# A change to a kernel

A Trainium2 kernel in raw Bass. Each change is traced through the code before it is run; then its result is given, and at the end why.

## The inputs

From the reference program:

~~~python
kernel_name = 'mk_dlrm_tower_d1_rec_r8_2ba5e7'
~~~

The reference program's inputs, by name, type and shape:

~~~text
dense_ctx: float32 [512, 16]
ids: int32 [512, 39]
tbl_0: float32 [1000, 16]
tbl_1: float32 [125000, 16]
tbl_2: float32 [1000, 16]
tbl_3: float32 [125000, 16]
tbl_4: float32 [12500, 16]
tbl_5: float32 [1000, 16]
tbl_6: float32 [125000, 16]
tbl_7: float32 [12500, 16]
tbl_8: float32 [1250, 16]
tbl_9: float32 [12500, 16]
tbl_10: float32 [125000, 16]
tbl_11: float32 [125000, 16]
tbl_12: float32 [12500, 16]
tbl_13: float32 [125000, 16]
tbl_14: float32 [1000, 16]
tbl_15: float32 [12500, 16]
tbl_16: float32 [1250, 16]
tbl_17: float32 [12500, 16]
tbl_18: float32 [1250, 16]
tbl_19: float32 [125000, 16]
tbl_20: float32 [1250, 16]
tbl_21: float32 [125000, 16]
tbl_22: float32 [125000, 16]
tbl_23: float32 [12500, 16]
tbl_24: float32 [125000, 16]
tbl_25: float32 [1250, 16]
tbl_26: float32 [1000, 16]
tbl_27: float32 [12500, 16]
tbl_28: float32 [125000, 16]
tbl_29: float32 [1250, 16]
tbl_30: float32 [125000, 16]
tbl_31: float32 [12500, 16]
tbl_32: float32 [1250, 16]
tbl_33: float32 [1250, 16]
tbl_34: float32 [1250, 16]
tbl_35: float32 [1000, 16]
tbl_36: float32 [1000, 16]
tbl_37: float32 [1000, 16]
tbl_38: float32 [125000, 16]
W_top1: float32 [272, 512]
b_top1: float32 [512]
W_top2: float32 [512, 256]
b_top2: float32 [256]
W_top3: float32 [256, 1]
L0_rec_W0: float32 [1, 1521, 128]
L0_rec_W1: float32 [1, 4992, 128]
~~~

## The kernel

This version passes the check below. Parts that the changes do not touch are left out, as marked.

~~~python
from contextlib import ExitStack
import numpy as np
import concourse.bass as bass
from concourse import mybir
ALU = mybir.AluOpType
ACT = mybir.ActivationFunctionType
F32 = mybir.dt.float32
F32R = mybir.dt.float32r
BF16 = mybir.dt.bfloat16
I32 = mybir.dt.int32
P = 128
FIELDS = 39
DIM = 16
BATCH = 512
HALF = 20
UNIT = 64
UNITS = BATCH // UNIT
BLOCK = 32
BLOCKS = BATCH // BLOCK
GROUP = 128
GROUPS = BATCH // GROUP
COLS = BLOCK * DIM
SUB = P // DIM
SUBS = BLOCK // SUB
WIDE = FIELDS + 1
TILES = 6
LEFT = FIELDS * (FIELDS + 1) // 2 - TILES * P
QUAD = 32
H1, H2 = 512, 256
def first_of_pair():
    return [p % FIELDS for p in range(P)]
def pair_tiles():
    first = first_of_pair()
# ... lines 34 to 38 left out
        open_fields.sort(key=lambda i: (need[i], i))
# ... lines 40 to 50 left out
    for _ in range(TILES):
        tiles.append([partners[i].pop() for i in first])
    return tiles
def part_row(field, part):
    return 64 * (field // HALF) + part * HALF + field % HALF
def selections():
# ... lines 57 to 59 left out
    for n, fields in enumerate(tiles):
# ... lines 61 to 68 left out
        for part in range(3):
# ... lines 70 to 72 left out
    first, none = first_of_pair(), FIELDS * FIELDS
    ij = np.full((TILES + 1, P), none)
    ji = np.full((TILES + 1, P), none)
    for t, second in enumerate(pair_tiles()):
        for p, (i, j) in enumerate(zip(first, second)):
            ij[t, p] = i * FIELDS + j
            if i != j:
                ji[t, p] = j * FIELDS + i
    for quadrant in range(4):
        for i in range(LEFT):
            ij[TILES, QUAD * quadrant + i] = i * FIELDS + i
    return ij, ji
def build(nc, table, ids, w0_ij, w0_ji, w1, sel, back, ident, dense, wt1, bt1, wt2, bt2, wt3, out):
    ctx = ExitStack()
    with ctx:
        def sb(name, shape, dt=F32):
            return ctx.enter_context(nc.sbuf_tensor(name, shape, dt))
        def bank(name, shape=(P, COLS), dt=F32):
            return ctx.enter_context(nc.psum_tensor(name, list(shape), dt))
        def sem(name):
            return ctx.enter_context(nc.semaphore(name))
        NPROD, NPART = 4, 6
        WARM_AFTER, WARM = 12, 26
        ids_sb = sb("ids_sb", [P, UNITS + 1, HALF], I32)
        rows = sb("rows", [P, UNITS, HALF], I32)
        gathered = sb("gathered", [P, 2, HALF, DIM])
        rest = sb("rest", [P, HALF, DIM])
        parts = sb("parts", [P, 2, DIM, 64], BF16)
        turned = sb("turned", [P, 2, UNIT * DIM], BF16)
        sel_f = sb("sel_f", [P, TILES + 2, P])
        sel_sb = sb("sel_sb", [P, TILES + 2, P], BF16)
# ... lines 104 to 111 left out
        first = sb("first", [P, 2, COLS])
# ... lines 113 to 117 left out
        x1 = sb("x1", [P, COLS])
        turned_hi = sb("turned_hi", [P, 2, SUBS, P], F32R)
        turned_lo = sb("turned_lo", [P, 2, SUBS, P], F32R)
        columns = sb("columns", [P, 2, UNIT // SUB, 2, WIDE], F32R)
        diag = sb("diag", [P, 2, SUBS, 2, SUB * WIDE], F32R)
        dots = sb("dots", [P, 2, WIDE, GROUP])
        w1_sb = sb("w1_sb", [P, FIELDS, P])
        dense_sb = sb("dense_sb", [P, GROUPS, DIM])
        dense_t = sb("dense_t", [DIM, BATCH])
        wt1_sb = sb("wt1_sb", [P, 2, H1])
        wtd_sb = sb("wtd_sb", [DIM, H1])
# ... lines 129 to 132 left out
        z2 = sb("z2", [P, GROUP])
# ... lines 134 to 138 left out
        sums = [bank(f"sums{i}") for i in range(2)]
        ring = [bank(f"ring{i}") for i in range(2)]
        tower = bank("tower")
# ... lines 142 to 144 left out
        w1_in = sem("w1_in")
        ring_low = sem("ring_low")
        tower_in = sem("tower_in")
        ready = sem("ready")
        zeroed = sem("zeroed")
        rows_ready = sem("rows_ready")
        nearly_in = sem("nearly_in")
# ... lines 152 to 154 left out
        ring_full = sem("ring_full")
        ring_drained = sem("ring_drained")
# ... lines 157 to 165 left out
        square_used = sem("square_used")
        sums_stored = sem("sums_stored")
        diag_in = [sem(f"diag_in{i}") for i in range(2)]
        tower_full = sem("tower_full")
        tower_drained = sem("tower_drained")
        stored = sem("stored")
        LATE = 1
        steps = [0, 1, 2, 3, "S", 4, 5]
        copy_order = [("first", 0), ("second", 0, 0), ("second", 0, 1), ("second", 0, 2)]
        copies_before = {}
        for k in range(BLOCKS):
            late = k == LATE
            for step, new in ((0, [("second", k, 3)]),
                              (1, [("squares", k), ("second", k, 4)]),
                              (2, [("first", k + 1)] * (not late) + [("second", k, 5)]),
                              (3, [("second", k + 1, 0)] * (not late)),
                              (4, [("first", k + 1), ("second", k + 1, 0)] if late else [("second", k + 1, 1)]),
                              (5, [("second", k + 1, 1)] * late + [("second", k + 1, 2)])):
                copies_before[k, step] = [x for x in new if x[1] < BLOCKS]
                copy_order += copies_before[k, step]
        copy_no = {what: n for n, what in enumerate(copy_order)}
        ring_order = [("dense", 0), ("field", 0, 0), ("field", 0, 1), ("columns", 0)]
        ring_after = {}
        for k in range(BLOCKS + 1):
            late = k == LATE
            fields, columns_of = [("field", k // 2 + 1, 0), ("field", k // 2 + 1, 1)], [("columns", k // 2 + 1)]
            for step, new in ((0, fields * (not late)),
                              (1, [("x1", k - 1)]),
                              (3, [("dot", k - 1, 0)]),
                              ("S", [("dot", k - 1, 1)] + fields * late),
                              (4, [("dot", k - 1, 2)] + columns_of * (not late)),
                              (5, [("dot", k - 1, 3)] + columns_of * late)):
                ring_after[k, step] = [x for x in new if (k > 0 if x[0] in ("x1", "dot") else k % 2 and k < BLOCKS - 1)]
                ring_order += ring_after[k, step]
        ring_no = {what: n for n, what in enumerate(ring_order)}
        low_no = {what: n for n, what in enumerate(x for x in ring_order if x[0] in ("columns", "x1"))}
        NMLP = 4
        tower_fills, tower_stores, spread = {}, {}, {}
        for g in range(GROUPS - 1):
            k = 4 * (g + 1)
            spread[g] = 3 if g == GROUPS - 2 else 2
            fills, stores = (((2, 4), (3, 1), (3, 4), (4, 1)), ((3, 0), (3, 2), (3, 5), (4, 2)))
            if g < GROUPS - 2:
                fills, stores = (((3, 4), (4, 0), (4, 3), (4, 5)), ((3, 5), (4, 2), (4, 4), (4, 5)))
            for n, (dk, step) in enumerate(fills):
                tower_fills[k + dk, step] = (g, n)
            for n, (dk, step) in enumerate(stores):
                tower_stores[k + dk, step] = (g, n)
        def by_sub(of):
            return of[:, 0:UNIT // SUB * WIDE].rearrange("p (s i) -> p s i", i=WIDE)
        block = ctx.enter_context(nc.Block())
        @block.sync
        def _(sp):
            sp.dma_start(ids_sb[:], ids).then_inc(ids_in, 16)
            sp.dma_start(sel_f[:], sel).then_inc(sel_in, 16)
            sp.dma_start(back_f[:], back).then_inc(sel_in, 16)
            sp.dma_start(ident_f[:], ident).then_inc(sel_in, 16)
            sp.dma_start(w0a[:], w0_ij).then_inc(w0_in, 16)
            sp.dma_start(w0b[:], w0_ji).then_inc(w0_in, 16)
            sp.dma_start(dense_sb[:], dense.rearrange("(g b) d -> b g d", b=GROUP)).then_inc(tower_in, 16)
            sp.dma_start(wt1_sb[:], wt1[0:2 * P, :].rearrange("(k p) n -> p k n", p=P)).then_inc(tower_in, 16)
            sp.dma_start(wtd_sb[:], wt1[2 * P:2 * P + DIM, :]).then_inc(tower_in, 16)
            sp.dma_start(wt2_sb[:], wt2.rearrange("(k p) n -> p k n", p=P)).then_inc(tower_in, 16)
            sp.dma_start(wt3_sb[:], wt3).then_inc(tower_in, 16)
            sp.dma_start(bt1_sb[:], bt1).then_inc(tower_in, 16)
            sp.dma_start(bt2_sb[:], bt2).then_inc(tower_in, 16)
            sp.dma_start(w1_sb[:], w1.rearrange("(i j) h -> j i h", i=FIELDS)).then_inc(w1_in, 16)
            sp.wait_ge(zeroed, 4)
            for k in range(BLOCKS):
                u, s0 = k // 2, SUBS * (k % 2)
                sp.wait_ge(ring_low, low_no["columns", u] + 1)
                if k >= 2:
                    sp.wait_ge(ring_full, ring_no["dot", k - 2, SUBS - 1] + 1)
                for b in range(SUB):
                    sp.dma_start(diag[DIM * b:DIM * b + DIM, k % 2, :, :, WIDE * b:WIDE * b + WIDE].bitcast(F32),
                                 columns[DIM * b:DIM * b + DIM, u % 2, s0:s0 + SUBS, :, :].bitcast(F32))\
                        .then_inc(diag_in[k % 2], 16)
            sp.wait_ge(tower_drained, NMLP * GROUPS)
            sp.dma_start(out.rearrange("b o -> o b"), y[:]).then_inc(stored, 16)
            sp.wait_ge(stored, 16)
        @block.gpsimd
        def _(pool):
            pool.memset(gathered[64:P, :, HALF - 1, :], 0.0).then_inc(zeroed, 1)
            pool.wait_ge(zeroed, 1)
            pool.memset(columns[:, :, :, 0, FIELDS:WIDE].bitcast(F32), 1.0).then_inc(zeroed, 1)
            pool.wait_ge(zeroed, 2)
            pool.memset(columns[:, :, :, 1, FIELDS:WIDE].bitcast(F32), 0.0).then_inc(zeroed, 1)
            pool.wait_ge(zeroed, 3)
            pool.memset(diag[:].bitcast(F32), 0.0).then_inc(zeroed, 1)
            pool.wait_ge(rows_ready, 1)
            for u in range(UNITS):
                if u >= 2:
                    pool.wait_ge(parts_ready, u - 1)
                for q in range(HALF):
                    n = P if HALF + q < FIELDS else UNIT
                    pool.indirect_dma_start(
                        gathered[0:n, u % 2, q, :], None, table,
                        bass.IndirectOffsetOnAxis(ap=rows[0:n, u, q:q + 1], axis=0)).then_inc(unit_in[u % 2], 16)
                    if (u, q) == (0, WARM_AFTER):
                        pool.memset(mark[:], 0.0).then_inc(nearly_in, 1)
        @block.vector
        def _(dve):
# ... lines 268 to 286 left out
            def split(u, step):
                g = gathered[:, u % 2, :, :].rearrange("p q d -> p d q")
                r = rest[:].rearrange("p q d -> p d q")
                high, middle, low = (parts[:, u % 2, :, HALF * n:HALF * n + HALF] for n in range(3))
                if step == 0:
                    dve.wait_ge(unit_in[u % 2], 16 * HALF * (u // 2 + 1))
                    if u == 0:
                        dve.wait_ge(zeroed, 1)
                    if u >= 2:
                        dve.wait_ge(ring_full, ring_no["field", u - 2, 1] + 1)
                    nc.vector.tensor_copy(high, g).then_inc(rest_step, 1)
                if step == 1:
                    dve.wait_ge(rest_step, 3 * u + 1)
                    nc.vector.tensor_tensor(r, g, high, ALU.subtract).then_inc(rest_step, 1)
                if step == 2:
                    dve.wait_ge(rest_step, 3 * u + 2)
                    nc.vector.tensor_copy(middle, r).then_inc(rest_step, 1)
                if step == 3:
                    dve.wait_ge(rest_step, 3 * u + 3)
                    nc.vector.tensor_tensor(low, r, middle, ALU.subtract).then_inc(parts_ready, 1)
            def product(m):
                k, t = divmod(m, TILES)
                n = copy_no["second", k, t]
                dve.wait_ge(first_ready, k + 1)
                dve.wait_ge(copied, n + 1)
                if m >= NPROD:
                    dve.wait_ge(lo_ready, m - NPROD + 1)
                nc.vector.tensor_tensor(prod[:, m % NPROD, :], first[:, k % 2, :], copies[n % 3][:], ALU.mult)\
                    .then_inc(prod_ready, 1)
            def low(m):
                dve.wait_ge(hi_ready, m + 1)
                if m >= NPART:
                    dve.wait_ge(tile_used, m - NPART + 1)
                nc.vector.tensor_tensor(prod_lo[:, m % NPART, :], prod[:, m % NPROD, :],
                                        prod_hi[:, m % NPART, :], ALU.subtract).then_inc(lo_ready, 1)
            def square_low(k):
                dve.wait_ge(square_hi, k + 1)
                half = square_parts[64:P, k % 2, :]
                nc.vector.tensor_tensor(half, square[64:P, k % 2, :], half, ALU.subtract).then_inc(square_ready, 1)
            def columns_low(u):
                n = ring_no["columns", u]
                dve.wait_ge(ring_drained, n + 1)
                if u >= 2:
                    dve.wait_ge(diag_in[1], 16 * SUB * (u - 1))
                nc.vector.tensor_tensor(columns[:, u % 2, :, 1, 0:FIELDS], by_sub(ring[n % 2])[:, :, 0:FIELDS],
                                        columns[:, u % 2, :, 0, 0:FIELDS], ALU.subtract).then_inc(ring_low, 1)
            def turned_low(k):
                n = ring_no["x1", k]
                dve.wait_ge(ring_drained, n + 1)
                if k >= 2:
                    dve.wait_ge(ring_full, ring_no["dot", k - 2, SUBS - 1] + 1)
                nc.vector.tensor_tensor(turned_lo[:, k % 2, :, :], ring[n % 2][:].rearrange("p (s h) -> p s h", h=P),
                                        turned_hi[:, k % 2, :, :], ALU.subtract).then_inc(ring_low, 1)
            def after(k, step):
                for what in ring_after.get((k, step), []):
                    if what[0] == "columns":
                        columns_low(what[1])
                    if what[0] == "x1":
                        turned_low(what[1])
            for step in range(4):
                split(0, step)
            columns_low(0)
            before = None
            product(0)
            product(1)
            for k in range(BLOCKS):
                for step in steps:
                    if step == "S":
                        square_low(k)
                    else:
                        m = TILES * k + step
                        if m + 2 < TILES * BLOCKS:
                            product(m + 2)
                        low(m)
                        if k == LATE and step in (1, 2):
                            split(1, 2 * (step - 1))
                            split(1, 2 * (step - 1) + 1)
                        if k % 2 == 0 and 0 < k < BLOCKS - 2 and step >= 4:
                            split(k // 2 + 1, 2 * (step - 4))
                            split(k // 2 + 1, 2 * (step - 4) + 1)
                    if before:
                        after(*before)
                    before = (k, step)
            after(*before)
            for step in steps:
                after(BLOCKS, step)
        @block.scalar
        def _(act):
            def store_field(u, half):
                n = ring_no["field", u, half]
                act.wait_ge(ring_full, n + 1)
                p0 = 64 * half
                if u >= 2 and half == 0:
                    act.wait_ge(copied, max(copy_no["second", 2 * u - 3, TILES - 1], copy_no["squares", 2 * u - 3]) + 1)
                    act.wait_ge(ring_full, ring_no["columns", u - 2] + 1)
                src = ring[n % 2][:].bitcast(BF16)[p0:p0 + 64, :].rearrange("p (d b) -> p b d", d=DIM)
                nc.scalar.copy(turned[p0:p0 + 64, u % 2, :].rearrange("p (b d) -> p b d", d=DIM), src)\
                    .then_inc(ring_drained, 1)
            def store_columns(u):
                n = ring_no["columns", u]
                act.wait_ge(ring_full, n + 1)
                if u >= 2:
                    act.wait_ge(diag_in[1], 16 * SUB * (u - 1))
                nc.scalar.copy(columns[:, u % 2, :, 0, 0:FIELDS], by_sub(ring[n % 2])[:, :, 0:FIELDS])\
                    .then_inc(ring_drained, 1)
            def store_first(k):
                n = copy_no["first", k]
                act.wait_ge(copied, n + 1)
                if k >= 2:
                    act.wait_ge(prod_ready, TILES * (k - 1))
                nc.scalar.copy(first[:, k % 2, :], copies[n % 3][:]).then_inc(first_ready, 1)
            def high(m):
                act.wait_ge(prod_ready, m + 1)
                if m >= NPART:
                    act.wait_ge(tile_used, m - NPART + 1)
                    act.wait_ge(lo_ready, m - NPART + 1)
                nc.scalar.copy(prod_hi[:, m % NPART, :], prod[:, m % NPROD, :]).then_inc(hi_ready, 1)
            def square_both(k):
                n = copy_no["squares", k]
                act.wait_ge(copied, n + 1)
                if k >= 2:
                    act.wait_ge(square_ready, k - 1)
                    act.wait_ge(square_used, k - 1)
                nc.scalar.activation(square[:, k % 2, :], copies[n % 3][:], ACT.Square).then_inc(squared, 1)
                act.wait_ge(squared, k + 1)
                nc.scalar.copy(square_parts[:, k % 2, :], square[:, k % 2, :]).then_inc(square_hi, 1)
            def store_x1(k):
                act.wait_ge(tile_used, TILES * (k + 1))
                if k:
                    act.wait_ge(ring_full, ring_no["x1", k - 1] + 1)
                nc.scalar.copy(x1[:], sums[k % 2][:]).then_inc(sums_stored, 1)
            def store_turned(k):
                n = ring_no["x1", k]
                act.wait_ge(ring_full, n + 1)
                if k >= 2:
                    act.wait_ge(ring_full, ring_no["dot", k - 2, SUBS - 1] + 1)
                nc.scalar.copy(turned_hi[:, k % 2, :, :], ring[n % 2][:].rearrange("p (s h) -> p s h", h=P))\
                    .then_inc(ring_drained, 1)
            def store_dots(k, s):
                n = ring_no["dot", k, s]
                g, at = divmod(k * BLOCK + s * SUB, GROUP)
                act.wait_ge(ring_full, n + 1)
                if g >= 2 and at == 0:
                    act.wait_ge(tower_full, NMLP * (g - 2) + 2)
                nc.scalar.copy(dots[:, g % 2, :, at:at + SUB].rearrange("p i b -> p b i"),
                               ring[n % 2][:, 0:SUB * WIDE].rearrange("p (b i) -> p b i", i=WIDE))\
                    .then_inc(ring_drained, 1)
            def tower_step(g, step):
                act.wait_ge(tower_full, NMLP * g + step + 1)
                if step == 0:
                    last = nc.scalar.copy(z2[:], tower[:, 0:GROUP])
                if step == 1:
                    for n in range(H1 // P):
                        last = nc.scalar.activation(h1[:, n, :], tower[:, GROUP * n:GROUP * n + GROUP], ACT.Relu,
                                                    bias=bt1_sb[:, n:n + 1])
                if step == 2:
                    for n in range(H2 // P):
                        last = nc.scalar.activation(h2[:, n, :], tower[:, GROUP * n:GROUP * n + GROUP], ACT.Relu,
                                                    bias=bt2_sb[:, n:n + 1])
                if step == 3:
                    last = nc.scalar.copy(y[:, GROUP * g:GROUP * g + GROUP], tower[0:1, 0:GROUP])
                last.then_inc(tower_drained, 1)
            act.wait_ge(ring_full, 1)
            nc.scalar.copy(dense_t[:], ring[0][0:DIM, :]).then_inc(ring_drained, 1)
            store_field(0, 0)
            store_field(0, 1)
            store_first(0)
            store_columns(0)
            def after(k, step):
                if step == 5 and k < BLOCKS:
                    store_x1(k)
                for what in copies_before.get((k, step), []):
                    if what[0] == "first" and k != LATE:
                        store_first(what[1])
                    if what[0] == "squares":
                        square_both(what[1])
                for what in ring_after[k, step] if (k, step) in ring_after else []:
                    {"field": store_field, "columns": store_columns, "x1": store_turned, "dot": store_dots}[what[0]](*what[1:])
                if (k, step) == (LATE, "S"):
                    store_first(k + 1)
                if (k, step) in tower_stores:
                    tower_step(*tower_stores[k, step])
            high(0)
            high(1)
            for k in range(BLOCKS):
                for step in steps:
                    if step != "S" and TILES * k + step + 2 < TILES * BLOCKS:
                        high(TILES * k + step + 2)
                    after(k, step)
            for step in steps:
                after(BLOCKS, step)
            for step in range(NMLP):
                tower_step(GROUPS - 1, step)
        @block.tensor
        def _(pe):
            def free_ring(n):
                if n >= 2:
                    was = ring_order[n - 2]
                    if was in low_no:
                        pe.wait_ge(ring_low, low_no[was] + 1)
                    else:
                        pe.wait_ge(ring_drained, n - 1)
            def turn_dense():
                pe.wait_ge(tower_in, 16 * 7)
                pe.wait_ge(ready, 4)
                for g in range(GROUPS):
                    mm = pe.transpose(ring[0][0:DIM, GROUP * g:GROUP * g + GROUP], dense_sb[:, g, :], ident_f[:])
                mm.then_inc(ring_full, 1)
            def turn_fields(u, half):
                n = ring_no["field", u, half]
                pe.wait_ge(parts_ready, u + 1)
                free_ring(n)
                p0 = 64 * half
                to = ring[n % 2][:].bitcast(BF16)
                for d in range(DIM):
                    mm = pe.transpose(to[p0:p0 + 64, UNIT * d:UNIT * d + UNIT], parts[p0:p0 + 64, u % 2, d, :],
                                      ident_b[p0:p0 + 64, p0:p0 + 64])
                mm.then_inc(ring_full, 1)
            def fields_by_column(u):
                pe.wait_ge(ring_drained, ring_no["field", u, 1] + 1)
                n = ring_no["columns", u]
                free_ring(n)
                for s in range(UNIT // SUB):
                    mm = pe.matmul(ring[n % 2][:, WIDE * s:WIDE * s + WIDE], turned[:, u % 2, P * s:P * s + P], back_sb[:],
                                   start=True, stop=True)
                mm.then_inc(ring_full, 1)
            def copy_rows(what):
                n = copy_no[what]
                kind, k = what[0:2]
                e = {"first": 0, "second": 1 + what[-1], "squares": TILES + 1}[kind]
                if kind == "first":
                    pe.wait_ge(ring_drained, ring_no["field", k // 2, 1] + 1)
                if n >= 3:
                    was = copy_order[n - 3]
                    if was[0] == "first":
                        pe.wait_ge(first_ready, was[1] + 1)
                    elif was[0] == "second":
                        pe.wait_ge(prod_ready, TILES * was[1] + was[2] + 1)
                    else:
                        pe.wait_ge(squared, was[1] + 1)
                at = COLS * (k % 2)
                pe.matmul(copies[n % 3][:], sel_sb[:, e, :], turned[:, k // 2 % 2, at:at + COLS],
                          start=True, stop=True).then_inc(copied, 1)
            def add_tile(k, t):
                m = TILES * k + t
                if t == 0 and k >= 2:
                    pe.wait_ge(sums_stored, k - 1)
                pe.wait_ge(lo_ready, m + 1)
                hi, lo = prod_hi[:, m % NPART, :], prod_lo[:, m % NPART, :]
                to = sums[k % 2][:]
                pe.matmul(to, w0_hi[:, t, :], hi, start=(t == 0), stop=False)
                pe.matmul(to, w0_hi[:, t, :], lo, start=False, stop=False)
                pe.matmul(to, w0_lo[:, t, :], hi, start=False, stop=(t == TILES - 1)).then_inc(tile_used, 1)
            def add_squares(k):
                pe.wait_ge(square_ready, k + 1)
                pe.matmul(sums[k % 2][:], w0_hi[:, TILES, :], square_parts[:, k % 2, :], start=False, stop=False)\
                    .then_inc(square_used, 1)
            def turn_x1(k):
                pe.wait_ge(sums_stored, k + 1)
                n = ring_no["x1", k]
                free_ring(n)
                for s in range(SUBS):
                    mm = pe.transpose(ring[n % 2][:, P * s:P * s + P], x1[:, P * s:P * s + P], ident_f[:])
                mm.then_inc(ring_full, 1)
            def dot(k, s):
                n = ring_no["dot", k, s]
                pe.wait_ge(ring_low, low_no["x1", k] + 1)
                pe.wait_ge(diag_in[k % 2], 16 * SUB * (k // 2 + 1))
                free_ring(n)
                to = ring[n % 2][:, 0:SUB * WIDE]
                hi, lo = turned_hi[:, k % 2, s, :], turned_lo[:, k % 2, s, :]
                pe.matmul(to, hi, diag[:, k % 2, s, 0, :], start=True, stop=False)
                pe.matmul(to, hi, diag[:, k % 2, s, 1, :], start=False, stop=False)
                pe.matmul(to, lo, diag[:, k % 2, s, 0, :], start=False, stop=True).then_inc(ring_full, 1)
            def second_layer(g, i0, i1):
                for i in range(i0, min(i1, FIELDS)):
                    if i == 0:
                        pe.wait_ge(w1_in, 16)
                        if g:
                            pe.wait_ge(tower_drained, NMLP * g)
                        pe.wait_ge(ring_drained, ring_no["dot", 4 * g + 3, SUBS - 1] + 1)
                    mm = pe.matmul(tower[:, 0:GROUP], w1_sb[:, i, :], dots[:, g % 2, i, :],
                                   start=(i == 0), stop=(i == FIELDS - 1))
                    if i == FIELDS - 1:
                        mm.then_inc(tower_full, 1)
            def tower_step(g, step):
                pe.wait_ge(tower_drained, NMLP * g + step)
                if step == 1:
                    if g == 0:
                        pe.wait_ge(ring_drained, 1)
                    for n in range(H1 // P):
                        to, cols = tower[:, GROUP * n:GROUP * n + GROUP], slice(P * n, P * n + P)
                        pe.matmul(to, wt1_sb[:, 0, cols], dots[:, g % 2, FIELDS, :], start=True, stop=False)
                        pe.matmul(to, wt1_sb[:, 1, cols], z2[:], start=False, stop=False)
                        mm = pe.matmul(to, wtd_sb[:, cols], dense_t[:, GROUP * g:GROUP * g + GROUP],
                                       start=False, stop=True)
                if step == 2:
                    for n in range(H2 // P):
                        for j in range(H1 // P):
                            mm = pe.matmul(tower[:, GROUP * n:GROUP * n + GROUP], wt2_sb[:, j, P * n:P * n + P],
                                           h1[:, j, :], start=(j == 0), stop=(j == H1 // P - 1))
                if step == 3:
                    for j in range(H2 // P):
                        mm = pe.matmul(tower[0:1, 0:GROUP], wt3_sb[:, j:j + 1], h2[:, j, :],
                                       start=(j == 0), stop=(j == H2 // P - 1))
                mm.then_inc(tower_full, 1)
            turn_dense()
            pe.wait_ge(nearly_in, 1)
            for _ in range(WARM):
                pe.matmul(tower[:], sel_sb[:, 0, :], sel_sb[:, 0:COLS // P, :], start=True, stop=True)
            turn_fields(0, 0)
            turn_fields(0, 1)
            for what in copy_order[:4]:
                copy_rows(what)
            fields_by_column(0)
            pe.wait_ge(ready, 9)
            fill = {"field": turn_fields, "columns": fields_by_column, "x1": turn_x1, "dot": dot}
            for k in range(BLOCKS + 1):
                g, kk = divmod(k, GROUP // BLOCK)
                for n, step in enumerate(steps):
                    for what in copies_before.get((k, step), []):
                        copy_rows(what)
                    if k < BLOCKS:
                        if step == "S":
                            add_squares(k)
                        else:
                            add_tile(k, step)
                    for what in ring_after.get((k, step), []):
                        fill[what[0]](*what[1:])
                    if g and kk and k < BLOCKS:
                        at = spread[g - 1] * (len(steps) * (kk - 1) + n)
                        second_layer(g - 1, at, at + spread[g - 1])
                    if tower_fills.get((k, step), (0, 0))[1]:
                        tower_step(*tower_fills[k, step])
            second_layer(GROUPS - 1, 0, FIELDS)
            for step in (1, 2, 3):
                tower_step(GROUPS - 1, step)
def kernel(dense_ctx, ids, W_top1, b_top1, W_top2, b_top2, W_top3, L0_rec_W0, L0_rec_W1, **tables):
    import concourse.bacc as bacc
    from concourse.bass_utils import run_bass_kernel_spmd
    tabs = [np.asarray(tables[f"tbl_{i}"]) for i in range(FIELDS)]
    starts = np.cumsum([0] + [t.shape[0] for t in tabs])[:FIELDS]
    indices = np.zeros((2, UNIT, UNITS + 1, HALF), np.int32)
    for f, n in ((0, HALF), (1, FIELDS - HALF)):
        of = np.asarray(ids)[:, HALF * f:HALF * f + n]
        indices[f, :, :UNITS, :n] = of.reshape(UNITS, UNIT, n).transpose(1, 0, 2)
        indices[f, :, UNITS, :n] = starts[HALF * f:HALF * f + n]
    sel, back = selections()
    ij, ji = pair_rows()
    w0 = np.concatenate([np.asarray(L0_rec_W0)[0], np.zeros((1, P), np.float32)])
    arrays = {
        "table": np.concatenate(tabs),
        "ids": indices.reshape(P, UNITS + 1, HALF),
        "w0_ij": np.ascontiguousarray(w0[ij.T]),
        "w0_ji": np.ascontiguousarray(w0[ji.T]),
        "w1": np.asarray(L0_rec_W1)[0],
        "sel": sel,
        "back": back,
        "ident": np.eye(P, dtype=np.float32),
        "dense": np.asarray(dense_ctx),
        "wt1": np.asarray(W_top1),
        "bt1": np.ascontiguousarray(np.asarray(b_top1).reshape(-1, P).T),
        "wt2": np.asarray(W_top2),
        "bt2": np.ascontiguousarray(np.asarray(b_top2).reshape(-1, P).T),
        "wt3": np.ascontiguousarray(np.asarray(W_top3).reshape(-1, P).T),
    }
    nc = bacc.Bacc("TRN2", target_bir_lowering=False, num_devices=1)
    args = {n: nc.dram_tensor(n, a.shape, mybir.dt.from_np(a.dtype), kind="ExternalInput").ap() for n, a in arrays.items()}
    out = nc.dram_tensor("out", (BATCH, 1), F32, kind="ExternalOutput").ap()
    build(nc, **args, out=out)
    return run_bass_kernel_spmd(nc, [arrays], core_ids=[0]).results[0]["out"]
~~~

## The check

Each version is built for the chip and then run in the instruction-level simulator with its race detector on. The run must end, and the outputs must be finite and agree with the reference within bounds. A version can fail by a data race, a semaphore race, a deadlock, NaN or inf, wrong values, a read of memory that it has not written, or a refusal by the build. The simulator fills memory that was never written with NaN and refuses most reads of bytes that still belong to an earlier tile. The race detector takes semaphore waits and drains, with what follows from them, as order. Queue order serves between TensorE's matmuls and transposes, except in the row-tile case below; on another engine it does not order a compute instruction's write after an earlier compute instruction's read, whatever the distance. It also counts as data races, when nothing orders them, two engines on one PSUM bank and 32-partition quadrant, reads included; two matmuls from different row tiles of one tiling mode into one bank and quadrant; and two Pool instructions in which different Q7 cores both read or both write the same 16 partitions, the cores being counted from each operand's start partition. A wait on an engine's compute instruction covers its earlier compute instructions. Most reads of SBUF or PSUM bytes last written under another tensor's name are refused, padding included.

## Change 1, to the kernel above

~~~diff
--- before.py
+++ after.py
@@ -82,6 +82,81 @@
         for i in range(LEFT):
             ij[TILES, QUAD * quadrant + i] = i * FIELDS + i
     return ij, ji
+NMLP = 4
+STEPS = TILES + 1
+PRM = dict(SPOS=4, D=3, DS=3, DA=4, CL=5, CR=0.5, X=1, D0=3, DD=1, F=7, C=2.4, FG=0.1, HA=2, FA=0.4, SA=3, XS=0.3,
+           EA=0.0, PA=2, LA=0, QA=0.2, TL=1.0, CO=1.0, SP=10.0, SD=0.5, Z0=7.2, ZR=2.0, T1=30.0, T2=31.5, T3=33.0, ET=1.0,
+           ZL=3.0, TG=2.0, NPROD=4, NPART=6, WARM_AFTER=12, WARM=0)
+def orders(p=PRM):
+    def tile_at(k, t):
+        return STEPS * k + (t if t < p["SPOS"] else t + 1)
+    pe, act, dve = [], [], []
+    pe += [(-100, ("dense", 0)), (-99, ("warm",)), (-98, ("field", 0, 0)), (-97, ("field", 0, 1)), (-50, ("columns", 0))]
+    act += [(-100, ("dense", 0)), (-98, ("field", 0, 0)), (-97, ("field", 0, 1)), (-50, ("columns", 0))]
+    dve += [(-98 + s / 10, ("split", 0, s)) for s in range(4)] + [(-50, ("columns", 0))]
+    for k in range(BLOCKS):
+        squares_at = STEPS * k + p["SPOS"]
+        first_key = STEPS * k - p["DA"]
+        floor = STEPS * k - p["CL"] if k % 2 == 0 and k else -90
+        first_key = max(first_key, floor)
+        if k == 0:
+            first_key = -90
+        pe.append((first_key - 0.5, ("first", k)))
+        act.append((first_key - 0.5 + p["FA"], ("first", k)))
+        new = [(tile_at(k, t) - p["D"], ("second", k, t)) for t in range(TILES)] + [(squares_at - p["DS"], ("squares", k))]
+        new.sort(key=lambda x: x[0])
+        for j, (key, what) in enumerate(new):
+            pe.append((max(key, floor + p["CR"] * (j + 1), first_key + 0.01 * (j + 1)) - 0.49, what))
+        for t in range(TILES):
+            n = tile_at(k, t)
+            pe.append((n, ("tile", k, t)))
+            act.append((n - p["HA"], ("high", k * TILES + t)))
+            dve.append((n - p["PA"] - 0.01, ("product", k * TILES + t)))
+            dve.append((n - p["LA"], ("low", k * TILES + t)))
+        pe.append((squares_at, ("sum_squares", k)))
+        act.append((squares_at - p["SA"], ("squares", k)))
+        dve.append((squares_at - p["QA"], ("squares", k)))
+        base = STEPS * (k + 1)
+        act.append((base - 1 + p["XS"], ("sums", k)))
+        pe.append((base + p["X"] + 0.1, ("x1", k)))
+        act.append((base + p["X"] + 0.1 + p["EA"], ("x1", k)))
+        dve.append((base + p["X"] + 0.1 + p["TL"], ("x1", k)))
+        for s_ in range(SUBS):
+            at = base + p["D0"] + p["DD"] * s_ + 0.2
+            pe.append((at, ("dot", k, s_)))
+            act.append((at + p["EA"], ("dot", k, s_)))
+    for u in range(1, UNITS):
+        base = STEPS * 2 * u
+        for h in range(2):
+            pe.append((base - p["F"] + 0.3 + p["FG"] * h, ("field", u, h)))
+            act.append((base - p["F"] + 0.3 + p["FG"] * h + p["EA"], ("field", u, h)))
+        pe.append((base - p["C"] + 0.4, ("columns", u)))
+        act.append((base - p["C"] + 0.4 + p["EA"], ("columns", u)))
+        dve.append((base - p["C"] + 0.4 + p["CO"], ("columns", u)))
+        dve += [(base - p["SP"] + p["SD"] * s_, ("split", u, s_)) for s_ in range(4)]
+    for g in range(GROUPS):
+        base = STEPS * 4 * (g + 1)
+        if g < GROUPS - 2:
+            rate, at = p["ZR"], (p["T1"], p["T2"], p["T3"])
+        elif g == GROUPS - 2:
+            e_ = p["Z0"] + 39 / p["ZL"] + 2.2; rate, at = p["ZL"], (e_, e_ + p["TG"], e_ + 2 * p["TG"])
+        else:
+            rate, at = 10, (100, 101, 102)
+            pe += [(base + 90 + i / 10, ("layer2", g, i)) for i in range(FIELDS)]
+            act += [(base + 99, ("tower", g, 0))]
+        if g < GROUPS - 1:
+            pe += [(base + p["Z0"] + i / rate, ("layer2", g, i)) for i in range(FIELDS)]
+            act.append((base + p["Z0"] + FIELDS / rate + p["ET"], ("tower", g, 0)))
+        for n, a in enumerate(at):
+            for part in range(4):
+                if n == 0:
+                    pe.append((base + a - (3 - part) * 0.4, ("tower", g, 1, part)))
+            if n:
+                pe.append((base + a, ("tower", g, n + 1, 0)))
+            act.append((base + a + p["ET"], ("tower", g, n + 1)))
+    def order(items):
+        return [what for _, what in sorted(items, key=lambda x: x[0])]
+    return order(pe), order(act), order(dve)
 def build(nc, table, ids, w0_ij, w0_ji, w1, sel, back, ident, dense, wt1, bt1, wt2, bt2, wt3, out):
     ctx = ExitStack()
     with ctx:
@@ -91,8 +166,8 @@
             return ctx.enter_context(nc.psum_tensor(name, list(shape), dt))
         def sem(name):
             return ctx.enter_context(nc.semaphore(name))
-        NPROD, NPART = 4, 6
-        WARM_AFTER, WARM = 12, 26
+        NPROD, NPART, WARM_AFTER, WARM = PRM["NPROD"], PRM["NPART"], PRM["WARM_AFTER"], PRM["WARM"]
+        pe_order, act_order, dve_order = orders(PRM)
         ids_sb = sb("ids_sb", [P, UNITS + 1, HALF], I32)
         rows = sb("rows", [P, UNITS, HALF], I32)
         gathered = sb("gathered", [P, 2, HALF, DIM])
@@ -169,48 +244,11 @@
         tower_full = sem("tower_full")
         tower_drained = sem("tower_drained")
         stored = sem("stored")
-        LATE = 1
-        steps = [0, 1, 2, 3, "S", 4, 5]
-        copy_order = [("first", 0), ("second", 0, 0), ("second", 0, 1), ("second", 0, 2)]
-        copies_before = {}
-        for k in range(BLOCKS):
-            late = k == LATE
-            for step, new in ((0, [("second", k, 3)]),
-                              (1, [("squares", k), ("second", k, 4)]),
-                              (2, [("first", k + 1)] * (not late) + [("second", k, 5)]),
-                              (3, [("second", k + 1, 0)] * (not late)),
-                              (4, [("first", k + 1), ("second", k + 1, 0)] if late else [("second", k + 1, 1)]),
-                              (5, [("second", k + 1, 1)] * late + [("second", k + 1, 2)])):
-                copies_before[k, step] = [x for x in new if x[1] < BLOCKS]
-                copy_order += copies_before[k, step]
+        copy_order = [x for x in pe_order if x[0] in ("first", "second", "squares")]
         copy_no = {what: n for n, what in enumerate(copy_order)}
-        ring_order = [("dense", 0), ("field", 0, 0), ("field", 0, 1), ("columns", 0)]
-        ring_after = {}
-        for k in range(BLOCKS + 1):
-            late = k == LATE
-            fields, columns_of = [("field", k // 2 + 1, 0), ("field", k // 2 + 1, 1)], [("columns", k // 2 + 1)]
-            for step, new in ((0, fields * (not late)),
-                              (1, [("x1", k - 1)]),
-                              (3, [("dot", k - 1, 0)]),
-                              ("S", [("dot", k - 1, 1)] + fields * late),
-                              (4, [("dot", k - 1, 2)] + columns_of * (not late)),
-                              (5, [("dot", k - 1, 3)] + columns_of * late)):
-                ring_after[k, step] = [x for x in new if (k > 0 if x[0] in ("x1", "dot") else k % 2 and k < BLOCKS - 1)]
-                ring_order += ring_after[k, step]
+        ring_order = [x for x in pe_order if x[0] in ("dense", "field", "columns", "x1", "dot")]
         ring_no = {what: n for n, what in enumerate(ring_order)}
         low_no = {what: n for n, what in enumerate(x for x in ring_order if x[0] in ("columns", "x1"))}
-        NMLP = 4
-        tower_fills, tower_stores, spread = {}, {}, {}
-        for g in range(GROUPS - 1):
-            k = 4 * (g + 1)
-            spread[g] = 3 if g == GROUPS - 2 else 2
-            fills, stores = (((2, 4), (3, 1), (3, 4), (4, 1)), ((3, 0), (3, 2), (3, 5), (4, 2)))
-            if g < GROUPS - 2:
-                fills, stores = (((3, 4), (4, 0), (4, 3), (4, 5)), ((3, 5), (4, 2), (4, 4), (4, 5)))
-            for n, (dk, step) in enumerate(fills):
-                tower_fills[k + dk, step] = (g, n)
-            for n, (dk, step) in enumerate(stores):
-                tower_stores[k + dk, step] = (g, n)
         def by_sub(of):
             return of[:, 0:UNIT // SUB * WIDE].rearrange("p (s i) -> p s i", i=WIDE)
         block = ctx.enter_context(nc.Block())
@@ -337,39 +375,9 @@
                     dve.wait_ge(ring_full, ring_no["dot", k - 2, SUBS - 1] + 1)
                 nc.vector.tensor_tensor(turned_lo[:, k % 2, :, :], ring[n % 2][:].rearrange("p (s h) -> p s h", h=P),
                                         turned_hi[:, k % 2, :, :], ALU.subtract).then_inc(ring_low, 1)
-            def after(k, step):
-                for what in ring_after.get((k, step), []):
-                    if what[0] == "columns":
-                        columns_low(what[1])
-                    if what[0] == "x1":
-                        turned_low(what[1])
-            for step in range(4):
-                split(0, step)
-            columns_low(0)
-            before = None
-            product(0)
-            product(1)
-            for k in range(BLOCKS):
-                for step in steps:
-                    if step == "S":
-                        square_low(k)
-                    else:
-                        m = TILES * k + step
-                        if m + 2 < TILES * BLOCKS:
-                            product(m + 2)
-                        low(m)
-                        if k == LATE and step in (1, 2):
-                            split(1, 2 * (step - 1))
-                            split(1, 2 * (step - 1) + 1)
-                        if k % 2 == 0 and 0 < k < BLOCKS - 2 and step >= 4:
-                            split(k // 2 + 1, 2 * (step - 4))
-                            split(k // 2 + 1, 2 * (step - 4) + 1)
-                    if before:
-                        after(*before)
-                    before = (k, step)
-            after(*before)
-            for step in steps:
-                after(BLOCKS, step)
+            for what in dve_order:
+                {"split": split, "columns": columns_low, "product": product, "low": low,
+                 "squares": square_low, "x1": turned_low}[what[0]](*what[1:])
         @block.scalar
         def _(act):
             def store_field(u, half):
@@ -446,37 +454,13 @@
                 if step == 3:
                     last = nc.scalar.copy(y[:, GROUP * g:GROUP * g + GROUP], tower[0:1, 0:GROUP])
                 last.then_inc(tower_drained, 1)
-            act.wait_ge(ring_full, 1)
-            nc.scalar.copy(dense_t[:], ring[0][0:DIM, :]).then_inc(ring_drained, 1)
-            store_field(0, 0)
-            store_field(0, 1)
-            store_first(0)
-            store_columns(0)
-            def after(k, step):
-                if step == 5 and k < BLOCKS:
-                    store_x1(k)
-                for what in copies_before.get((k, step), []):
-                    if what[0] == "first" and k != LATE:
-                        store_first(what[1])
-                    if what[0] == "squares":
-                        square_both(what[1])
-                for what in ring_after[k, step] if (k, step) in ring_after else []:
-                    {"field": store_field, "columns": store_columns, "x1": store_turned, "dot": store_dots}[what[0]](*what[1:])
-                if (k, step) == (LATE, "S"):
-                    store_first(k + 1)
-                if (k, step) in tower_stores:
-                    tower_step(*tower_stores[k, step])
-            high(0)
-            high(1)
-            for k in range(BLOCKS):
-                for step in steps:
-                    if step != "S" and TILES * k + step + 2 < TILES * BLOCKS:
-                        high(TILES * k + step + 2)
-                    after(k, step)
-            for step in steps:
-                after(BLOCKS, step)
-            for step in range(NMLP):
-                tower_step(GROUPS - 1, step)
+            def store_dense(_):
+                act.wait_ge(ring_full, 1)
+                nc.scalar.copy(dense_t[:], ring[0][0:DIM, :]).then_inc(ring_drained, 1)
+            for what in act_order:
+                {"dense": store_dense, "field": store_field, "columns": store_columns, "first": store_first,
+                 "high": high, "squares": square_both, "sums": store_x1, "x1": store_turned,
+                 "dot": store_dots, "tower": tower_step}[what[0]](*what[1:])
         @block.tensor
         def _(pe):
             def free_ring(n):
@@ -486,7 +470,7 @@
                         pe.wait_ge(ring_low, low_no[was] + 1)
                     else:
                         pe.wait_ge(ring_drained, n - 1)
-            def turn_dense():
+            def turn_dense(_):
                 pe.wait_ge(tower_in, 16 * 7)
                 pe.wait_ge(ready, 4)
                 for g in range(GROUPS):
@@ -529,6 +513,8 @@
                           start=True, stop=True).then_inc(copied, 1)
             def add_tile(k, t):
                 m = TILES * k + t
+                if t == 0:
+                    pe.wait_ge(ready, 9)
                 if t == 0 and k >= 2:
                     pe.wait_ge(sums_stored, k - 1)
                 pe.wait_ge(lo_ready, m + 1)
@@ -558,28 +544,28 @@
                 pe.matmul(to, hi, diag[:, k % 2, s, 0, :], start=True, stop=False)
                 pe.matmul(to, hi, diag[:, k % 2, s, 1, :], start=False, stop=False)
                 pe.matmul(to, lo, diag[:, k % 2, s, 0, :], start=False, stop=True).then_inc(ring_full, 1)
-            def second_layer(g, i0, i1):
-                for i in range(i0, min(i1, FIELDS)):
-                    if i == 0:
-                        pe.wait_ge(w1_in, 16)
-                        if g:
-                            pe.wait_ge(tower_drained, NMLP * g)
-                        pe.wait_ge(ring_drained, ring_no["dot", 4 * g + 3, SUBS - 1] + 1)
-                    mm = pe.matmul(tower[:, 0:GROUP], w1_sb[:, i, :], dots[:, g % 2, i, :],
-                                   start=(i == 0), stop=(i == FIELDS - 1))
-                    if i == FIELDS - 1:
-                        mm.then_inc(tower_full, 1)
-            def tower_step(g, step):
+            def second_layer(g, i):
+                if i == 0:
+                    pe.wait_ge(w1_in, 16)
+                    if g:
+                        pe.wait_ge(tower_drained, NMLP * g)
+                    pe.wait_ge(ring_drained, ring_no["dot", 4 * g + 3, SUBS - 1] + 1)
+                mm = pe.matmul(tower[:, 0:GROUP], w1_sb[:, i, :], dots[:, g % 2, i, :],
+                               start=(i == 0), stop=(i == FIELDS - 1))
+                if i == FIELDS - 1:
+                    mm.then_inc(tower_full, 1)
+            def tower_step(g, step, part):
                 pe.wait_ge(tower_drained, NMLP * g + step)
                 if step == 1:
-                    if g == 0:
+                    if g == 0 and part == 0:
                         pe.wait_ge(ring_drained, 1)
-                    for n in range(H1 // P):
-                        to, cols = tower[:, GROUP * n:GROUP * n + GROUP], slice(P * n, P * n + P)
-                        pe.matmul(to, wt1_sb[:, 0, cols], dots[:, g % 2, FIELDS, :], start=True, stop=False)
-                        pe.matmul(to, wt1_sb[:, 1, cols], z2[:], start=False, stop=False)
-                        mm = pe.matmul(to, wtd_sb[:, cols], dense_t[:, GROUP * g:GROUP * g + GROUP],
-                                       start=False, stop=True)
+                    to, cols = tower[:, GROUP * part:GROUP * part + GROUP], slice(P * part, P * part + P)
+                    pe.matmul(to, wt1_sb[:, 0, cols], dots[:, g % 2, FIELDS, :], start=True, stop=False)
+                    pe.matmul(to, wt1_sb[:, 1, cols], z2[:], start=False, stop=False)
+                    mm = pe.matmul(to, wtd_sb[:, cols], dense_t[:, GROUP * g:GROUP * g + GROUP],
+                                   start=False, stop=True)
+                    if part < H1 // P - 1:
+                        return
                 if step == 2:
                     for n in range(H2 // P):
                         for j in range(H1 // P):
@@ -590,37 +576,18 @@
                         mm = pe.matmul(tower[0:1, 0:GROUP], wt3_sb[:, j:j + 1], h2[:, j, :],
                                        start=(j == 0), stop=(j == H2 // P - 1))
                 mm.then_inc(tower_full, 1)
-            turn_dense()
-            pe.wait_ge(nearly_in, 1)
-            for _ in range(WARM):
-                pe.matmul(tower[:], sel_sb[:, 0, :], sel_sb[:, 0:COLS // P, :], start=True, stop=True)
-            turn_fields(0, 0)
-            turn_fields(0, 1)
-            for what in copy_order[:4]:
-                copy_rows(what)
-            fields_by_column(0)
-            pe.wait_ge(ready, 9)
-            fill = {"field": turn_fields, "columns": fields_by_column, "x1": turn_x1, "dot": dot}
-            for k in range(BLOCKS + 1):
-                g, kk = divmod(k, GROUP // BLOCK)
-                for n, step in enumerate(steps):
-                    for what in copies_before.get((k, step), []):
-                        copy_rows(what)
-                    if k < BLOCKS:
-                        if step == "S":
-                            add_squares(k)
-                        else:
-                            add_tile(k, step)
-                    for what in ring_after.get((k, step), []):
-                        fill[what[0]](*what[1:])
-                    if g and kk and k < BLOCKS:
-                        at = spread[g - 1] * (len(steps) * (kk - 1) + n)
-                        second_layer(g - 1, at, at + spread[g - 1])
-                    if tower_fills.get((k, step), (0, 0))[1]:
-                        tower_step(*tower_fills[k, step])
-            second_layer(GROUPS - 1, 0, FIELDS)
-            for step in (1, 2, 3):
-                tower_step(GROUPS - 1, step)
+            def warm_up():
+                if WARM:
+                    pe.wait_ge(nearly_in, 1)
+                for _ in range(WARM):
+                    pe.matmul(tower[:], sel_sb[:, 0, :], sel_sb[:, 0:COLS // P, :], start=True, stop=True)
+            for what in pe_order:
+                if what[0] in ("first", "second", "squares"):
+                    copy_rows(what)
+                else:
+                    {"dense": turn_dense, "warm": warm_up, "field": turn_fields, "columns": fields_by_column,
+                     "tile": add_tile, "sum_squares": add_squares, "x1": turn_x1, "dot": dot,
+                     "layer2": second_layer, "tower": tower_step}[what[0]](*what[1:])
 def kernel(dense_ctx, ids, W_top1, b_top1, W_top2, b_top2, W_top3, L0_rec_W0, L0_rec_W1, **tables):
     import concourse.bacc as bacc
     from concourse.bass_utils import run_bass_kernel_spmd
~~~

### Trace

1. Hunks in diff order.
 - New module code `NMLP`, `STEPS`, `PRM`, `orders`: builds three lists of work items, sorted by a key, for PE, Activation and Vector.
 - `NPROD, NPART, WARM_AFTER, WARM` now come from `PRM`. WARM falls from 26 to 0.
 - `copy_order`, `ring_order` (and so `copy_no`, `ring_no`, `low_no`) are filtered from `pe_order`; `copies_before`, `ring_after`, `tower_fills` are gone.
 - Vector, Activation and PE loops become dispatch tables over the lists.
 - `ready` 9 moves into `add_tile`; `second_layer` takes one i; `tower_step` on PE takes a `part`; the `nearly_in` wait is conditional.
 - Touched: PSUM `ring`, `copies`, `sums`, `tower`, and every semaphore used by position. No shape or allocation changes.

2. Dispatch and names. `("warm",)` calls `warm_up()`, `("dense", 0)` calls `turn_dense(_)` and `store_dense(_)`. PE tower items are 4-tuples `(…, g, step, part)`; Activation ones are `(…, g, step)`. `split` takes (u, s), and `square_low`, `columns_low`, `turned_low` take one number. Every `p[...]` key is in `PRM`. No printed line still uses `LATE` or `steps`. This matches.

3. Does Activation drain the ring in the order in which PE fills it? Both keys use the same expressions and `EA` is 0. With j the block of keys 7j, odd j gives fields at 7j+0.3 and 0.4, x1(j-1) at 1.1, dots at 3.2 and 4.2, columns at 5.0, dots at 5.2 and 6.2. Even j has x1 and the four dots only. There are no ties. Start: dense -100, fields -98 and -97, columns -50 on both. So `ring_drained` counts agree with `ring_no`.

4. Does Vector raise `ring_low` in the order of `low_no`? PE has columns(u) at 14u-2 and x1(k) at 7k+8.1. Vector has 14u-1 and 7k+9.1. Both are shifted by 1.0, since `TL` and `CO` are 1.0. First trips: columns 0, x1 0 (8.1), columns 1 (12), x1 1 (15.1), x1 2 (22.1), columns 2 (26). The order is the same.

5. Two ring banks: `free_ring(n)` waits for n-2. For odd j: x1 (1.1) needs field half 0 drained (0.3); dot 0 (3.2) needs half 1 (0.4); dot 1 (4.2) needs x1 low (2.1); columns (5.0) needs dot 0 drained (3.2); dot 2 (5.2) needs dot 1 (4.2); dot 3 (6.2) needs columns low (6.0). Each cause has a smaller key. At the start, fields(1,1) is n=5 and waits for columns 0 through `ring_low` 1, raised at -49. A `ring_low` increment follows `dve.wait_ge(ring_drained, n + 1)`, so the Activation read of the bank is covered too.

6. Three copy banks. Relative to 7k, PE copies stand at: second 0 at -3.49, 1 at -2.49, 2 at -1.49, 3 at -0.49, squares 0.51, second 4 at 1.51, first(k+1) 2.5, second 5 at 2.51. Releases of n-3:
 - second 0 needs product(k-1,4), -4.01.
 - second 1 needs first(k) stored, -4.1.
 - second 2 needs product(k-1,5), -3.01.
 - second 3 needs product 0, -2.01.
 - squares needs product 1, -1.01.
 - second 4 needs product 2, -0.01.
 - first(k+1) needs product 3, 0.99.
 - second 5 needs Activation squares, 1.0.
 All are earlier. Block 0 has first at -90.5 and then second 0, 1, 2; second 2 is n=3 and waits for first(0), stored at -90.1. Block 15 has no first(16), so second 5 waits for second 3. The even-block floor 7k-5 stays below the other keys (k=2: first 9.5, second 0 at 10.51), and fields(1) are drained at 7.4.

7. Product chain. Tile at n: product n-2.01, high n-2, low n, PE tile n. product needs copied (n-3.49) and low(m-4); high needs tile m-6. `sum_squares` at 7k+4 follows square_low at 3.8, which follows the Activation pair at 1.0. Tile 0 starts the sum, squares come between tiles 3 and 4, and tile 5 stops it. store_x1 at 7k+6.3 follows tile 5 at 7k+6, and turn_x1 comes at 7k+8.1.

8. Can equal keys form a cycle? At one key, Activation waits on PE, and PE waits on Vector's low. Vector waits only on smaller keys. No circle arises in the main stream.

9. Tower, g=0 (base 28): layer2 at 35.2 to 54.2, after dot(3,3) at 34.2; Activation step 0 at 55.7; PE parts 56.8 to 58.0; drained 59; step 2 at 59.5, drained 60.5; step 3 at 61, drained 62. Group 1 begins at 63.2. Group 2 (base 84): layer2 from 91.2, after group 1's last drain at 90 and dot(11,3) at 90.2; Activation step 0 and PE part 0 both at about 105.2, but that Activation item needs layer2 only, ended at 103.9. Group 3: part 0 at 210.8 waits for Activation at 211, which needs layer2 ending at 205.8. The remaining equal keys (213, 214) run PE 2, Activation 1 before it, in a line. No deadlock there.

10. Splitting step 1 into four parts: could another tower writer or reader come between? `tower_full` rises only after part 3 because of `if part < H1 // P - 1: return`, and Activation's step 1 waits for 4g+2. The Trainium skill's PSUM page says that `first_mm` clears bits over the whole bank, but each part finishes its three matmuls before the next starts. Other matmuls in between go to other banks.

11. dots reuse: k=8 stores at 66.2 and waits for `tower_full` 2, raised at 58. k=12 stores at 94.2 and waits for 6, raised at 86. Both precede.

12. Waits removed. `nearly_in` guarded only pacing; `mark` has no printed reader. Before `ready` 9, PE now also makes second(0,3), which reads `sel_sb[:, 4, :]`. Is it written? The setup lines 268 to 286 of Vector are left out. They stand before `split`, and all Activation and Pool code is printed without a `ready` increment. turn_fields waits for `parts_ready` 1, set by Vector's later split(0,3), and the check states that such a wait covers earlier instructions. tile(0,0) still waits for 9 before using `w0_hi`.

13. Reuse that leans on order. `turned`: store_field(u,0) waits for second(2u-3,5) and squares, with every other copy of that block earlier on PE, and for columns(u-2). `columns`: the wait on `diag_in[1]` covers odd blocks; the even block 2u-4 is covered because Activation stored dots(2u-4) earlier, behind PE's `diag_in` wait. `parts` and `rest`: split(u) at 14u-10 to 14u-8.5, before fields at 14u-6.7, with steps in order and `rest_step` waits intact. The diag DMAs for k need dot(k-2,3) at 7k-0.8 and feed dot(k,0) at 7k+10.2.

14. Forecast: no fault was found. The riskiest access is PE's early read of `sel_sb` for second(0,3), closed by `pe.wait_ge(parts_ready, u + 1)`. The next is the ring reuse, closed by `free_ring` with matching orders. The left-out setup lines are the remaining doubt. The version is expected to pass.

Verdict before the run: it passes the check (chance of passing: 90 in 100).

### Result

The version passed the check.

## Why change 1 passed

A near version deadlocked:

~~~text
DeadlockException: Deadlock detected!
simulate(): machine quiescent with 18 timeline(s) still parked — deadlock:
  Core 0: PE waits for ACT, ACT waits for PE.
  Core 0: PE is stuck at I-4077 (Matmult, kernel.py:563): tower_drained (Sem130) is 8 and must be >= 9. ACT I-2360 (TensorCopy, kernel.py:445) would add 1, but comes 5 instructions after I-2351, where ACT is stuck; 7 more instructions would add to it.
  Core 0: ACT is stuck at I-2351 (TensorCopy, kernel.py:439): ring_full (Sem114) is 94 and must be >= 95. PE I-4085 (Matmult, kernel.py:546) would add 1, but comes 6 instructions after I-4077, where PE is stuck; 10 more instructions would add to it.
[cut]
~~~

From that version to this one:

~~~diff
--- before.py
+++ after.py
@@ -140,5 +140,5 @@
             rate, at = p["ZR"], (p["T1"], p["T2"], p["T3"])
         elif g == GROUPS - 2:
-            rate, at = p["ZL"], (p["Z0"] + 39 / p["ZL"] + 1.0, p["Z0"] + 39 / p["ZL"] + 1.0 + p["TG"], p["Z0"] + 39 / p["ZL"] + 1.0 + 2 * p["TG"])
+            e_ = p["Z0"] + 39 / p["ZL"] + 2.2; rate, at = p["ZL"], (e_, e_ + p["TG"], e_ + 2 * p["TG"])
         else:
             rate, at = 10, (100, 101, 102)
~~~

Each engine runs its list in order, so a list hangs if PE waits for an Activation item that sits behind an Activation item needing later PE work. The spot that hung is group 2 (base 84). Its Activation step 0 has key 84 + 7.2 + 13 + 1.0 = 105.2. PE part 0 must wait for that step by `pe.wait_ge(tower_drained, NMLP * g + step)`, that is 9.

In the near version PE part 0 had key 84 + 21.2 - 1.2 = 104.0. `dot(13,3)` has key 98 + 6.2 = 104.2 on both engines, so PE stopped at 104.0 before issuing it, and Activation stopped at 104.2 before reaching its tower step. The message fits. `tower_drained` is 8 and needs 9. `ring_full` is 94 and needs 95, and `dot(13,3)` is the 95th ring fill: 4 at the start, 21 for units 1 to 7, and 14 blocks of 5. The message names instructions and source lines, not blocks, so the match to `dot(13,3)` is by this count.

With `e_ = p["Z0"] + 39 / p["ZL"] + 2.2`, part 0 moves to 105.2. `dot(13,3)` is then issued first, Activation stores it, and its step 0 can drain the tower. The rule comes from the code and the message; the Trainium skill's PSUM page calls the ScalarE queue strict FIFO.

On a chip. No chip run of this version is shown, and a pass in the simulator leaves that open.

The trace in hindsight. The forecast was right. Step 9 decided it by placing PE part 0 and Activation step 0 of group 2 at 105.2, but "needs layer2 only" looks at that item's own wait. It does not check that `dot(13,3)` at 104.2, ahead of it on Activation, is issued by PE before part 0; this is the pair that hung the near version.

Step 5 is false in "raised at -49": Vector's `("columns", 0)` has key -50, and PE's has -50 too. Its conclusion stands, since field(1,1) comes at 7.4. For the same reason "Vector waits only on smaller keys" in step 8 is false at the start: `columns_low(0)` waits for Activation's `store_columns(0)`, whose key is also -50. PE, Activation and Vector follow each other in a line there, so no cycle arises.

Step 12 rested on the left-out Vector lines for when `sel_sb` is written. The pass settles that doubt in the simulator.

To carry over. When hand-placed schedules become sorted key lists per engine, check each wait of one engine on another not only against the item that signals but against every item queued ahead of that item, asking whether any needs work that the waiting engine issues later.
